# A change to a kernel

A Trainium2 kernel in raw Bass. Each change is traced through the code before it is run; then its result is given, and at the end why.

## The inputs

From the reference program:

~~~python
kernel_name = 'mk_conv_preact_d4_conv_nchw64_r2_c9aec5'
~~~

The reference program's inputs, by name, type and shape:

~~~text
x: float32 [4, 32, 96, 96]
L0_conv_w_qkv: float32 [96, 32]
L0_conv_rel_h: float32 [1, 14, 1, 4]
L0_conv_rel_w: float32 [1, 1, 14, 4]
L1_conv_W_ih: float32 [512, 32]
L1_conv_W_hh: float32 [512, 128]
L1_conv_b_ih: float32 [512]
L1_conv_b_hh: float32 [512]
L1_conv_W_lin: float32 [32, 128]
L1_conv_b_lin: float32 [32]
L2_conv_p_w: float32 [18, 32, 3, 3]
L2_conv_p_b: float32 [18]
L2_conv_m_w: float32 [9, 32, 3, 3]
L2_conv_m_b: float32 [9]
L2_conv_conv_w: float32 [32, 32, 3, 3]
L3_conv_M: float32 [8, 8]
~~~

## The kernel

This version passes the check below. Parts that the changes do not touch are left out, as marked.

~~~python
import itertools
from contextlib import ExitStack
import concourse.bass as bass
from concourse import mybir
F32 = mybir.dt.float32
BF16 = mybir.dt.bfloat16
I32 = mybir.dt.int32
U32 = mybir.dt.uint32
ALU = mybir.AluOpType
ACT = mybir.ActivationFunctionType
AX = mybir.AxisListType
P = 128
B, C, H, W = 4, 32, 96, 96
J = 4
R = H // J
HALO = 3
XR = R + 2 * HALO
GN_EPS = 1e-5
BLOCK = 8
WIN = BLOCK + 2 * HALO
HEADS = 4
D = C // HEADS
NB = 6
KEYS = WIN * WIN
HKEYS = KEYS // 2
HWIN = WIN // 2
QS = BLOCK * BLOCK
SCOLS = NB * BLOCK + 2 * HALO
NTERM = 6
ROWS = NTERM * 2 * D
NT = R // BLOCK
NG = 2 * NT
NU = NG * J
KR = 4
SLOTS = (3, 2, 2, 2)
# ... lines 36 to 39 left out
HID = 128
CHUNKS = ((0, 8), (8, 24), (24, 48), (48, 96))
CHUNK = max(b - a for a, b in CHUNKS)
LIN = 8
# ... lines 44 to 46 left out
HIST = 16
NTAP = 9
PADW = W + 2
NOFF = 2 * NTAP
NOUT = NOFF + NTAP
BLK = 32
NCOL = W // BLK
TROWS = R + 2
NROWS = TROWS + 1
# ... lines 56 to 58 left out
OFFSET_ROWS = ((4, 8, 8, 4), (8, 8, 8), (8, 8, 8), (8, 8, 8))
CHUNK_OF = [(p, sum(rows[:m]), rows[m]) for p, rows in enumerate(OFFSET_ROWS) for m in range(len(rows))]
CHUNKS_UPTO = [sum(len(rows) for rows in OFFSET_ROWS[:p]) for p in range(B + 1)]
UNITS = R * NCOL
UNIT_AT = [(n, u) for n, (_, _, rows) in enumerate(CHUNK_OF) for u in range(rows * NCOL)]
GUNITS = NCOL
NGRP = UNITS // GUNITS
GN = GUNITS * BLK
ADDS = 2
NADD = NGRP // ADDS
SLOTS2 = 4
RING = 6
# ... lines 71 to 77 stand in the diff
NPAIR = W // PAIR
FIRST = 4
HALVES = ((0, FIRST), (FIRST, NPAIR))
USES = ((("q", 0), ("o", 0), ("o", 1)), (("k", 0), ("k", 1)), (("v", 0), ("v", 1)), (("v", 2),))
# ... lines 82 to 84 left out
    kind, i = USES[b][s]
    of = {"q": G + 2, "k": G + 2, "v": G + 1, "o": G - 1}[kind]
# ... lines 87 to 105 left out
MISC = misc_order()
# ... lines 107 to 116 left out
    due, done = [], 0
    for n, upto in stages:
        due += [PARTS * done + PARTS * (upto - done) * (i + 1) // n for i in range(n)]
        done = upto
    return due
def first_point(due, units):
    return next(i for i, n in enumerate(due) if n >= PARTS * units)
def convolution_points(due):
    convolve_at, add_at = [], []
    for k in range(B * NGRP):
        at = first_point(due, GUNITS * (k + 1)) + 2
        if k % ADDS == 0 and k:
            at = max(at, add_at[-1] + 1)
        convolve_at.append(at)
        if k % ADDS == ADDS - 1:
            add_at.append(at + 2)
    return convolve_at, add_at
# ... lines 134 to 181 stand in the diff
    w_q, w_k, w_v, rel, head_mask, head_rows, ones_rows = l0
    w_ih, w_hh, b_ih, b_hh, w_lin, b_lin = l1
# ... lines 184 to 189 stand in the diff
    ctx = ExitStack()
    with ctx:
        def sb(name, shape, dt=F32, where=ctx):
            return where.enter_context(nc.sbuf_tensor(name, shape, dt))
        def sem(name):
            return ctx.enter_context(nc.semaphore(name))
        x = sb("x", [P, B, XR, W])
        ident = sb("ident", [P, P])
# ... lines 198 to 204 left out
        wa = sb("wa", [P, 4 * HID], BF16)
        wb = sb("wb", [P, 4 * HID], BF16)
        bw = sb("bw", [P, 4 * HID], BF16)
        blin = sb("blin", [P, 1])
        wout = sb("wout", [P, NTAP, J * C])
        obias = sb("obias", [P, 1])
# ... lines 211 to 216 stand in the diff
        var = sb("var", [P, 1])
        std = sb("std", [P, 1])
# ... lines 219 to 255 left out
            sig = sb("sig", [HID, 3, W], where=a1)
            gc = sb("gc", [HID, 2, W], where=a1)
            prod = sb("prod", [HID, 2, W], where=a1)
            tcell = sb("tcell", [HID, W], where=a1)
            hist = sb("hist", [HID, HIST, W], where=a1)
            ones = sb("ones", [96, 2 * W], BF16, where=a1)
            whh = sb("whh", [HID, 4 * HID], where=a1)
            wlin = sb("wlin", [HID, C], where=a1)
        with ExitStack() as a2:
            near = sb("near", [P, NROWS, PADW + 1], where=a2)
# ... lines 266 to 276 left out
            mask = sb("mask", [P, CH, NTAP], where=a2)
            mx0 = sb("mx0", [P, CH, NTAP], where=a2)
            mx1 = sb("mx1", [P, CH, NTAP], where=a2)
# ... lines 280 to 295 stand in the diff
        bank = [bank0[:, :]] + [gates_all[:, 512 * i:512 * (i + 1)] for i in range(4)] + [b[:, :] for b in last]
        out_ps = [bank[0][:, ADDS * GN * i:ADDS * GN * (i + 1)] for i in range(2)]
        mean_ps = bank[0][:, 2 * ADDS * GN:2 * ADDS * GN + 1]
# ... lines 299 to 304 left out
        gate = [bank[1 + n][:, 0:2 * W] for n in range(4)]
        warm_ps = bank[7][:, 0:2 * W]
        weight_ps = bank[5][:, 0:GUNITS * NTAP * 4]
        sum_ps = bank[5][:, GUNITS * NTAP * 4:GUNITS * NTAP * 4 + NTAP * C].rearrange("p (n c) -> p n c", c=C)
        lin_ps = [bank[5 if p == 0 else 7][:, 0:LIN * R] for p in range(B)]
        turn_ps = bank[1:5]
# ... lines 311 to 318 stand in the diff
        later_in = sem("later_in")
# ... lines 320 to 377 left out
        if_act = sem("if_act")
# ... lines 379 to 381 left out
        o_act = sem("o_act")
# ... lines 383 to 395 left out
        tab_stored = sem("tab_stored")
        off_done = sem("off_done")
        off_out = sem("off_out")
        raw_done = sem("raw_done")
        mask_done = sem("mask_done")
        chain = sem("chain")
# ... lines 402 to 407 left out
        samp_turned = sem("samp_turned")
        convolved = sem("convolved")
        rows_added = sem("rows_added")
        dense_consts_in = sem("dense_consts_in")
# ... lines 412 to 420 stand in the diff
        dense_read = sem("dense_read")
        dense_summed = sem("dense_summed")
# ... lines 423 to 428 left out
        MATH = 21
# ... lines 430 to 432 left out
        def wait(eng, s, value):
            if value > 0:
                eng.wait_ge(s, value)
        def windows_of(strip_rows):
            (part, parts), (row, rows), (col, _) = strip_rows.ap
# ... lines 438 to 443 stand in the diff
            def load_x(p):
                for i in range(3):
                    rows = slice((0, 11, 19)[i], (11, 19, XR)[i])
                    sp.dma_start(x[:, p, rows, :], x_in[p, :, rows, :]).then_inc(x_loaded[p][i], 16)
# ... lines 448 to 505 left out
            def sequence_parts(p):
# ... lines 507 to 509 left out
                for k, (first, last) in enumerate(CHUNKS):
                    n = len(CHUNKS) * p + k
                    sp.wait_ge(part_ready, n + 1)
                    sp.dma_start(x_parts[:, :, first:last, :], part[:, :, 0:last - first, :]).then_inc(parts_out, 16)
                    sp.wait_ge(parts_out, 16 * (n + 1))
# ... lines 515 to 520 stand in the diff
                sp.dma_start(x[C:P, p, HALO - 1, :], x[0:P - C, p, HALO + R - 1, :]).then_inc(halo_in, 16)
                sp.dma_start(x[0:P - C, p, HALO + R, :], x[C:P, p, HALO, :]).then_inc(halo_in, 16)
                sp.dma_start(cw[:, :, :].rearrange("p t o -> p (t o)"), conv_w).then_inc(taps_in, 16)
                sp.dma_start(base[:, :, :].rearrange("p u n -> p (u n)"), pix_base).then_inc(base_in, 16)
                rows_of = tables[p].rearrange("(s j r) k -> s j r k", s=PADW, j=J)
                for a, b, copies in TSTORES:
# ... lines 527 to 540 stand in the diff
                    sp.dma_start(out[p, :, BS * r:BS * (r + 1), :], image(p)[:, BS * r:BS * (r + 1), :]).then_inc(out_stored, 16)
            load_x(0)
            for dst, src in ((trows[:, :], tile_rows), (ccols[:, :], cell_cols)):
                sp.dma_start(dst, src).then_inc(dense_consts_in, 16)
# ... lines 545 to 549 left out
            for p in range(B):
                attention(p)
                sequence_parts(p)
                if p == 0:
# ... lines 554 to 560 stand in the diff
        @block.gpsimd
        def _(pool):
            n = 0
            def then(ins):
                nonlocal n
                ins.then_inc(pool_step, 1)
                n += 1
                pool.wait_ge(pool_step, n)
# ... lines 569 to 626 left out
        def _(act):
# ... lines 628 to 742 left out
            def lstm(p):
                def cast_part(k, i):
# ... lines 745 to 750 left out
                    act.activation(part[:, i, 0:T], xn[:, 0:T], ACT.Copy).then_inc(part_cast, 1)
                normalise()
                if p == 0:
                    act.wait_ge(later_in, 16 * 4)
# ... lines 755 to 760 stand in the diff
                    if p == 0:
                        act.wait_ge(f_done, tt + 1)
                        act.activation(sig[:, 0, :], gate[0][:, h:h + W], ACT.Sigmoid).then_inc(f_act, 1)
                        act.wait_ge(g_done, tt + 1)
                        act.activation(gc[:, 0, :], gate[1][:, h:h + W], ACT.Tanh).then_inc(g_act, 1)
                        act.wait_ge(i_done, tt + 1)
                        act.activation(sig[:, 1, :], gate[2][:, late:late + W], ACT.Sigmoid).then_inc(i_act, 1)
                        act.wait_ge(o_done, tt + 1)
# ... lines 769 to 785 stand in the diff
                                   bias=shift[:, p % 2, 2:3], scale=rstd[:, p % 2, 2:3]).then_inc(near_ready, 1)
                def copy_rows(i):
                    rows = TURNS[i]
                    act.wait_ge(tab_turned, len(TURNS) * p + i + 1)
                    act.activation(tab[:, :, rows[0]:rows[-1] + 1, :].rearrange("p j r k -> p r j k"),
                                   turn_ps[i % 4][0:PADW, 0:2 * P * len(rows)].rearrange("p (r j k) -> p r j k", j=J, k=2 * C),
                                   ACT.Copy).then_inc(tab_copied, 1)
# ... lines 793 to 810 left out
                for i in range(EARLY):
# ... lines 812 to 823 stand in the diff
                    wait(act, row_turned, n - 1)
                    rows = x[:, p, HALO + BS * r:HALO + BS * (r + 1), :].rearrange("p h (c w) -> p c h w", w=PAIR)
                    act.activation(xr[:, r % 2].rearrange("p c (h w) -> p c h w", w=PAIR), rows, ACT.Identity,
                                   bias=shift[:, p % 2, 3:4], scale=rstd[:, p % 2, 3:4]).then_inc(row_normed, 1)
                def evacuate(r):
                    n = NT * p + r
                    act.wait_ge(row_turned, n + 1)
                    wait(act, row_multiplied, n - 1)
                    for i, (a, b) in enumerate(HALVES):
                        act.activation(xt[:, r % 2, a:b, :], t_ps[i][:, 0:P * (b - a)].rearrange("p (c n) -> p c n", n=P),
# ... lines 834 to 880 stand in the diff
            gn_count = 0
# ... lines 882 to 907 left out
            def record(p, kind, k, pixels):
                nonlocal records_made
                to = conv_stats[:, p, 6 * k:6 * k + 6] if kind == 3 else stats[:, p % 2, kind, 6 * k:6 * k + 6]
# ... lines 911 to 922 stand in the diff
                    ins.then_inc(dense_chain, 1)
                    k += 1
                    dve.wait_ge(dense_chain, k)
                if d == 0:
                    dve.wait_ge(dense_consts_in, 32)
                then(dve.tensor_scalar(cell[:, :, :], left, float(CELL + 1), None, ALU.is_ge))
                for a in range(2, CELLS):
                    then(dve.scalar_tensor_tensor(out=cell[:, :, :], in0=left, scalar=float(CELL * a + 1), in1=cell[:, :, :],
# ... lines 931 to 939 stand in the diff
                then(dve.scalar_tensor_tensor(out=hat, in0=hat, scalar=-1.0, in1=hat, op0=ALU.mult, op1=ALU.max))
                then(dve.tensor_scalar(hat, hat, -1.0, 1.0, ALU.mult, ALU.add))
                then(dve.scalar_tensor_tensor(out=hat, in0=hat, scalar=0.0, in1=mask[:, here, :].rearrange("p u n -> p (u n)").unsqueeze(2).to_broadcast(
# ... lines 943 to 957 stand in the diff
                g = ORDINAL[uu]
                slot, (chunk, at) = g % RING, UNIT_AT[uu]
                if uu % GUNITS == 0:
                    wait(dve, weighted, 2 * g)
# ... lines 962 to 971 left out
            def add_corners(uu):
# ... lines 973 to 977 left out
                dve.tensor_tensor(sum_ps, sum_ps, got[:, slot, :, 2 * C:3 * C], ALU.add).then_inc(corners_added, 1)
                dve.wait_ge(corners_added, 2 * g + 1)
                dve.tensor_tensor(sum_ps, sum_ps, got[:, slot, :, C:2 * C], ALU.add).then_inc(corners_added, 1)
            def turn(uu):
# ... lines 982 to 988 stand in the diff
                    wait(dve, samp_turned, uu)
                    dve.tensor_tensor(samp[:, :, :], sum_ps, got[:, g % RING, :, 0:C], ALU.add).then_inc(reduced, 1)
                    dve.wait_ge(reduced, g + 1)
                    of = samp[:, :, :]
# ... lines 993 to 995 left out
            def add_rows(n):
                p, k = n // NADD, n % NADD
                dve.wait_ge(convolved, ADDS * (n + 1))
                rows = image(p)[:, ADDS * k:ADDS * (k + 1), :].rearrange("p h w -> p (h w)")
                dve.tensor_tensor(rows, out_ps[n % 2], rows, ALU.add).then_inc(rows_added, 1)
                dve.wait_ge(rows_added, n + 1)
                record(p, 3, k, rows)
            def point():
# ... lines 1004 to 1011 stand in the diff
                        weigh(parts_done // PARTS)
# ... lines 1013 to 1023 left out
            def attention(p):
# ... lines 1025 to 1085 left out
                def add_attention(G, i):
# ... lines 1087 to 1097 left out
                    if G % 2 == 1 and i == 1:
                        dve.wait_ge(x_added, n + 1)
                        for k in range(2):
                            half = top + BLOCK // 2 * k
                            record(p, 1, 2 * (G // 2) + k, image(p)[:, half:half + BLOCK // 2, :].rearrange("p h w -> p (h w)"))
# ... lines 1103 to 1108 stand in the diff
                    dve.wait_ge(x_loaded[p][i // 2], 16)
                    record(p, 0, i, image(p)[:, 4 * i:4 * i + 4, :].rearrange("p h w -> p (h w)"))
# ... lines 1111 to 1180 left out
                        load_strip(G + 3)
# ... lines 1182 to 1187 stand in the diff
                    if k >= 1:
                        dve.wait_ge(parts_out, 16 * n)
                    dve.tensor_scalar(xn[:, 0:last - first], image(p).rearrange("p f t -> p t f")[:, first:last, :],
                                      mean[:, p % 2, 1:2], rstd[:, p % 2, 1:2], ALU.subtract, ALU.mult).then_inc(y_ready, 1)
# ... lines 1192 to 1219 left out
                for t in range(W):
# ... lines 1221 to 1239 left out
                    for k, at in ((2, 1), (3, 9)):
                        if t == at:
                            columns(k)
                        if t == at + 2:
# ... lines 1244 to 1250 stand in the diff
                dve.tensor_scalar(x[0:C, p, HALO - 1, :], x[0:C, p, HALO - 1, :], 0.0, mean[0:C, p % 2, 2:3],
                                  ALU.mult, ALU.add).then_inc(near_pads, 1)
                dve.tensor_scalar(x[P - C:P, p, HALO + R:HALO + R + 2, :], x[P - C:P, p, HALO + R:HALO + R + 2, :], 0.0,
# ... lines 1254 to 1263 left out
            def pixel_math(n):
# ... lines 1265 to 1267 left out
                def then(ins):
                    nonlocal k
                    ins.then_inc(chain, 1)
                    k += 1
                    dve.wait_ge(chain, k)
# ... lines 1273 to 1298 left out
                for q, (mxq, fy) in enumerate(((mx0, rest), (mx0, frac), (mx1, rest), (mx1, frac))):
                    dve.tensor_tensor(weight[:, n % SLOTS2, 0:N, :, q], mxq[:, 0:N, :], fy[:, 0:N, NTAP:NOFF], ALU.mult).then_inc(chain, 1)
# ... lines 1301 to 1308 stand in the diff
            def transform(p):
                def add(r):
# ... lines 1311 to 1334 left out
        @block.tensor
        def _(pe):
# ... lines 1337 to 1343 stand in the diff
                pe.wait_ge(gn_aggr, i + 1)
                pe.matmul(mean_ps, quart[:, :], mv[:, 0:1], start=True, stop=True).then_inc(gn_mean, 1)
# ... lines 1346 to 1348 left out
            def convolve(k):
                n = k // ADDS
                pe.wait_ge(samp_turned, GUNITS * (k + 1))
                if k % ADDS == 0:
                    wait(pe, rows_added, n)
                at = GN * (k % ADDS)
# ... lines 1355 to 1390 stand in the diff
                point_count += 1
                while fills_done < FILL_AT[i]:
# ... lines 1393 to 1549 left out
            def lstm(p):
                def both_inputs(first):
# ... lines 1552 to 1554 left out
                    wait(pe, o_act, W * p + first)
# ... lines 1556 to 1571 stand in the diff
                def inputs(first, last, gates):
                    for k, (begin, _) in enumerate(CHUNKS):
# ... lines 1574 to 1611 left out
                if p == 0:
                    pe.wait_ge(weights_ready, 1)
# ... lines 1614 to 1619 stand in the diff
                else:
                    both_inputs(0)
                for t in range(W):
# ... lines 1623 to 1633 left out
                    if t % LIN == 0 and t > 0:
# ... lines 1635 to 1641 stand in the diff
                def turn(i):
# ... lines 1643 to 1650 left out
                def offsets(n):
# ... lines 1652 to 1655 left out
                    for half in range(2):
                        wait(pe, off_out, 2 * (n - 1) + half + 1)
                        for tap in range(NTAP):
                            top = first + rows // 2 * half + tap // 3
                            mm = pe.matmul(off_ps[half][:, 0:rows // 2 * W], cw[:, tap, :],
                                           near[:, top:top + rows // 2, tap % 3:tap % 3 + W], start=(tap == 0), stop=(tap == NTAP - 1))
# ... lines 1662 to 1679 stand in the diff
                    pe.wait_ge(row_normed, n + 1)
                    wait(pe, turned_out, 2 * n)
# ... lines 1682 to 1685 left out
                def multiply(r):
# ... lines 1687 to 1689 left out
                    for c in range(NPAIR):
                        i = c // FIRST
                        mm = pe.matmul(o_ps[i][:, P * (c - FIRST * i):P * (c - FIRST * i + 1)], xt[:, r % 2, c, :], kron[:, :],
# ... lines 1693 to 1699 stand in the diff
                        turn(r + 1)
# ... lines 1701 to 1707 left out
            for p in range(B):
# ... lines 1709 to 1715 stand in the diff
            transform(2)
            points(REST[1])
# ... lines 1718 to 1728 left out
        return nc.dram_tensor(name, array.shape, mybir.dt.from_np(array.dtype), kind="ExternalInput").ap()
# ... lines 1730 to 1754 left out
        rows = np.zeros((96, 4 * HID), np.float32)
        rows[0] = rows[32] = rows[64] = b
# ... lines 1757 to 1762 left out
    bias = np.zeros((J, BLK), np.float32)
# ... lines 1764 to 1785 left out
~~~

## The check

Each version is built for the chip and then run in the instruction-level simulator with its race detector on. The run must end, and the outputs must be finite and agree with the reference within bounds. A version can fail by a data race, a semaphore race, a deadlock, NaN or inf, wrong values, a read of memory that it has not written, or a refusal by the build. The simulator fills memory that was never written with NaN and refuses most reads of bytes that still belong to an earlier tile.

## Change 1, to the kernel above

~~~diff
--- before.py
+++ after.py
@@ -71,7 +71,7 @@
 TURNS = [(r, r + 1) for r in range(1, R + 2, 2)] + [(0,)]
 NEAR_ROWS = ((0, 9), (9, 17), (17, NROWS))
 NEAR_FOR = [next(n + 1 for n, (_, b) in enumerate(NEAR_ROWS) if max(rows) < b) for rows in TURNS]
-EARLY = 4
+EARLY = 8
 TSTORES = ((1, 9, 4), (9, 17, 8), (17, 25, 12), (25, 27, 13), (0, 1, 14))
 BS = 8
 PAIR = 2 * BS
@@ -134,48 +134,63 @@
 PARTS = 3
 TABLE_POINTS = 4
 FLUSH = 8
-ATTENDED = (0, 28, 95, 167)
+ATTENDED = (0, 28, 96, 167)
 STEPPED = (0, 59, 127, 199)
-PREPARED = (0, 66, 138, 210)
+PREPARED = (0, 68, 138, 210)
 SHARED = (213, 216, 230)
 REST = (10, 58 + FLUSH)
 DUE = due_parts()
 CONVOLVE_AT, ADD_AT = convolution_points(DUE)
 LAST = B - 1
-DENSE_GROUPS = (8, 15, 22)
-DENSE = {UNITS * LAST + GUNITS * k + i: GUNITS * d + i for d, k in enumerate(DENSE_GROUPS) for i in range(GUNITS)}
+DENSE_GROUPS = tuple((p, 20) for p in range(LAST)) + ((LAST, 8), (LAST, 15), (LAST, 22))
+DENSE = {UNITS * p + GUNITS * k + i: GUNITS * d + i for d, (p, k) in enumerate(DENSE_GROUPS) for i in range(GUNITS)}
+DENSE_UNIT = {v: uu for uu, v in DENSE.items()}
 GATHERED = [uu for uu in range(B * UNITS) if uu not in DENSE]
 ORDINAL = {uu: g for g, uu in enumerate(GATHERED)}
 DUNITS = len(DENSE)
+GSTEPS = GUNITS * NTAP
+LSTEPS = GSTEPS * LAST
 DSTEPS = DUNITS * NTAP
 CELLS = 4
 CELL = W // CELLS
 FINE = CELL + 1
 KTILES = H // 32
-FINES = ((0, 13), (13, FINE))
+HALF = C // 2 * FINE
+PIECES = 2 * KTILES
 TAPS3 = NTAP // 3
+HATS = 3
+SPREADS = 2
+SAMPLES = 2 * GUNITS
+LATER_HATS = sum(p == LAST for p, _ in DENSE_GROUPS) - 1
+LOCATIONS = GUNITS * NTAP * CELLS
 FAR = 1000.0
-def band_rows(t):
-    at = 32 * t
-    while at < 32 * (t + 1):
-        j = at // R
-        upto = min(R * (j + 1), 32 * (t + 1))
-        yield at - 32 * t, upto - 32 * t, j, at - R * j + 1
-        at = upto
+FIRST_PIECE = 14
+FIRST_HAT = 8
+def pieces_upto(t):
+    n = t - FIRST_PIECE + 1
+    return min(max(4 * (n // 2) + 3 * (n % 2), 0), PIECES * GSTEPS)
+def step_points():
+    sums = []
+    for s in range(GSTEPS):
+        half = [next(t for t in range(W) if pieces_upto(t) >= PIECES * s + KTILES * (h + 1)) for h in range(2)]
+        sums += [half[0] + 1, half[1] + 1, half[1] + 2]
+    hats = [FIRST_HAT + NTAP * n + i for n in range(3 * GUNITS) for i in range(2 * KTILES)]
+    return sums, hats
+SUM_AT, HAT_AT = step_points()
 def dense_points(due):
     resting = len(due) - REST[1] - (NT + 1) - REST[0]
     points = [*range(resting, resting + REST[0]), *range(resting + REST[0] + NT + 1, len(due))]
-    steps, done, last = [0] * len(due), 0, -1
-    for k in DENSE_GROUPS:
+    steps, done, last = [LSTEPS] * len(due), LSTEPS, -1
+    for k in (k for p, k in DENSE_GROUPS if p == LAST):
         usable = [i for i in points if i > last and due[i - 1] < PARTS * (UNITS * LAST + GUNITS * k + 1)]
         for m, i in enumerate(usable):
-            steps[i] = done + GUNITS * NTAP * (m + 1) // len(usable)
-        done += GUNITS * NTAP
+            steps[i] = done + GSTEPS * (m + 1) // len(usable)
+        done += GSTEPS
         last = usable[-1]
     for i in range(1, len(due)):
         steps[i] = max(steps[i], steps[i - 1])
     held = steps[resting + REST[0] - 1]
-    ahead = [min(n + 2, held if i < resting + REST[0] + NT + 1 else DSTEPS) if n else 0 for i, n in enumerate(steps)]
+    ahead = [min(n + 2, held if i < resting + REST[0] + NT + 1 else DSTEPS) if n > LSTEPS else LSTEPS for i, n in enumerate(steps)]
     return steps, ahead, held
 DENSE_AT, FILL_AT, DENSE_HELD = dense_points(DUE)
 def network(nc, x_in, l0, l1, l2, l3, out):
@@ -184,6 +199,8 @@
     conv_w, out_bias, pix_base, out_w, identity, quarter, tile_rows, cell_cols = l2
     m_left, m_right, same_block = l3
     tables = [nc.dram_tensor(f"sample_table{p}", [TABLE, 2 * C], F32, kind="Internal").ap() for p in range(B)]
+    planes = [nc.dram_tensor(f"planes{p}", [C, H, PADW + 1], F32, kind="Internal").ap() for p in range(B)]
+    locations = [nc.dram_tensor(f"locations{d}", [LOCATIONS, P], F32, kind="Internal").ap() for d in range(len(DENSE_GROUPS))]
     k_parts = nc.dram_tensor("k_parts", [2, P, NTERM, NB * KEYS], BF16, kind="Internal").ap()
     q_parts = nc.dram_tensor("q_parts", [2, P, NTERM, NB * 2 * QS], BF16, kind="Internal").ap()
     x_parts = nc.dram_tensor("x_parts", [P, 3, W, R], BF16, kind="Internal").ap()
@@ -211,6 +228,8 @@
         kron = sb("kron", [P, P])
         trows = sb("trows", [P, KTILES])
         ccols = sb("ccols", [P, FINE])
+        first_hat = sb("first_hat", [P, GUNITS, NTAP, FINE])
+        located = sb("located", [LOCATIONS, 1 + LATER_HATS, P])
         eps = sb("eps", [P, 1])
         mv = sb("mv", [P, 2])
         dev = sb("dev", [P, 1])
@@ -280,16 +299,19 @@
             cell = sb("cell", [P, GUNITS, NTAP], where=a2)
             other = sb("other", [P, GUNITS, NTAP], where=a2)
             inner = sb("inner", [P, GUNITS, NTAP], where=a2)
-            cell_rows = sb("cell_rows", [P, DUNITS, NTAP, CELLS], where=a2)
-            col_hat = sb("col_hat", [P, DUNITS, NTAP, FINE], where=a2)
+            cell_rows = sb("cell_rows", [P, 1 + LATER_HATS, GUNITS, NTAP, CELLS], where=a2)
         with ExitStack() as a3:
             xr = sb("xr", [P, 2, NPAIR, P], where=a3)
             xt = sb("xt", [P, 2, NPAIR, P], where=a3)
-            cells = sb("cells", [P, KTILES, FINE, C], where=a3)
-            row_hat = sb("row_hat", [P, 2, KTILES, NTAP, P], where=a3)
-            spanned = sb("spanned", [P, FINE, C], where=a3)
-            broad = sb("broad", [P, 2, TAPS3 * CELLS, 32], where=a3)
-            dsamp = sb("dsamp", [P, DUNITS, NTAP, C], where=a3)
+        with ExitStack() as a4:
+            sb("steps_below", [P, 10440], where=a4)
+            cells = sb("cells", [P, KTILES, C, FINE], where=a4)
+            row_hat = sb("row_hat", [P, HATS, KTILES, TAPS3, P], where=a4)
+            sb("maths_below", [P, 929], where=a4)
+            spread = sb("spread", [P, SPREADS, NTAP, P], where=a4)
+            spanned = sb("spanned", [P, C, FINE], where=a4)
+            dsamp = sb("dsamp", [P, SAMPLES, NTAP, C], where=a4)
+            later_hat = sb("later_hat", [P, LATER_HATS, GUNITS, NTAP, FINE], where=a4)
         bank0 = ctx.enter_context(nc.psum_tensor("bank0", [P, 512], F32))
         gates_all = ctx.enter_context(nc.psum_tensor("gates", [P, 2048], F32))
         last = [ctx.enter_context(nc.psum_tensor(f"bank{i}", [P, 512], F32)) for i in range(5, 8)]
@@ -311,8 +333,11 @@
         off_ps = bank[6:8]
         t_ps = bank[1:3]
         o_ps = bank[3:5]
+        both_gate = [bank[1][:, 0:2 * W], bank[2][:, 0:2 * W], bank[2][:, 2 * W:4 * W], bank[3][:, 0:2 * W]]
+        both_if = bank[2][:, 0:4 * W].rearrange("p (g m) -> p g m", g=2)
         dense_ps = (bank[1:3], bank[3:5])
-        spread_ps = bank[6:8]
+        step_dense_ps = (bank[4], bank[6])
+        located_ps = bank[1]
         x_loaded = [[sem(f"x_loaded{p}{i}") for i in range(3)] for p in range(B)]
         quart_in = sem("quart_in")
         consts_in = sem("consts_in")
@@ -412,9 +437,11 @@
         cells_in = sem("cells_in")
         dense_chain = sem("dense_chain")
         dense_ready = sem("dense_ready")
-        rows_broad = sem("rows_broad")
-        rows_spread = sem("rows_spread")
-        spread_read = sem("spread_read")
+        plane_stored = sem("plane_stored")
+        rows_turned = sem("rows_turned")
+        rows_copied = sem("rows_copied")
+        rows_stored = sem("rows_stored")
+        spread_in = [sem(f"spread_in{i}") for i in range(SPREADS)]
         hat_begun = sem("hat_begun")
         hat_ready = sem("hat_ready")
         dense_filled = sem("dense_filled")
@@ -438,6 +465,13 @@
             return bass.AP(strip_rows.tensor, strip_rows.offset, [[part, parts], [BLOCK * col, NB], [row, rows], [col, WIN]])
         def image(p):
             return x[:, p, HALO:HALO + R, :]
+        def hats_of(d):
+            late = d - LAST
+            return first_hat if late <= 0 else later_hat[:, late - 1]
+        def sums_of(s, h):
+            return (step_dense_ps[h] if s < LSTEPS else dense_ps[s % 2][h])[:, 0:HALF]
+        def groups_of(p):
+            return [d for d, (of, _) in enumerate(DENSE_GROUPS) if of == p]
         block = ctx.enter_context(nc.Block())
         @block.sync
         def _(sp):
@@ -515,6 +549,8 @@
                     for row, piece in enumerate((0, 1, 2, 0)):
                         sp.dma_start(xs[C * row:C * (row + 1), :, first:last, :].rearrange("c j t f -> c j (t f)"),
                                      x_parts[:, piece, first:last, :].rearrange("(j c) t f -> c j (t f)", j=J)).then_inc(xs_in[k], 16)
+                    if k == 1 and p > 0:
+                        load_cells(p - 1)
             def prepare(p):
                 sp.wait_ge(lin_added, W // LIN * (p + 1))
                 wait(sp, tab_stored, 16 * len(TSTORES) * p)
@@ -527,14 +563,18 @@
                     sp.wait_ge(tab_copied, len(TURNS) * p + copies)
                     sp.dma_start(rows_of[:, :, a:b, :].rearrange("s j r k -> s j (r k)"),
                                  tab[:, :, a:b, :].rearrange("s j r k -> s j (r k)")).then_inc(tab_stored, 16)
-            def load_cells():
-                sp.wait_ge(tab_stored, 16 * len(TSTORES) * B)
-                pixels = tables[LAST].rearrange("(s j r) k -> j r s k", s=PADW, j=J)
+                sp.dma_start(planes[p].rearrange("c (j r) s -> j c (r s)", j=J), near[:, 1:1 + R, :].rearrange("p r s -> p (r s)")).then_inc(
+                    plane_stored, 16)
+                for i, d in enumerate(groups_of(p)):
+                    sp.wait_ge(rows_copied, d + 1)
+                    sp.dma_start(locations[d], located[:, i, :]).then_inc(rows_stored, 16)
+            def load_cells(p):
+                sp.wait_ge(plane_stored, 16 * (p + 1))
                 for t in range(KTILES):
                     for a in range(CELLS):
-                        for first, last, j, r in band_rows(t):
-                            sp.dma_start(cells[32 * a + first:32 * a + last, t],
-                                         pixels[j, r:r + last - first, CELL * a + 1:CELL * a + 1 + FINE, 0:C]).then_inc(cells_in, 16)
+                        sp.dma_start(cells[32 * a:32 * (a + 1), t],
+                                     planes[p][:, 32 * t:32 * (t + 1), CELL * a + 1:CELL * a + 1 + FINE].rearrange("c y f -> y c f")).then_inc(
+                                         cells_in, 16)
             def store_rows(p):
                 for r in range(NT):
                     sp.wait_ge(row_added, 2 * (NT * p + r + 1))
@@ -554,7 +594,7 @@
                     for later in range(1, B):
                         load_x(later)
                 prepare(p)
-            load_cells()
+            load_cells(LAST)
             for p in range(B):
                 store_rows(p)
             sp.wait_ge(out_stored, 16 * NT * B)
@@ -755,6 +795,10 @@
                 for k in range(2):
                     for i in range(2):
                         cast_part(k, i)
+                hats_done = 0
+                if p > 0:
+                    for v in range(GUNITS * (p - 1), GUNITS * (p - 1) + SPREADS):
+                        load_spread(v)
                 for t in range(W):
                     tt = W * p + t
                     h, late = W * (t % 2), W * ((t + 1) % 2)
@@ -769,17 +813,20 @@
                         act.activation(sig[:, 2, :], gate[3][:, late:late + W], ACT.Sigmoid).then_inc(o_act, 1)
                     else:
                         act.wait_ge(g_done, tt + 1)
-                        act.activation(gc[:, 0, :], gate[0][:, h:h + W], ACT.Tanh)
+                        act.activation(gc[:, 0, :], both_gate[0][:, h:h + W], ACT.Tanh)
                         act.wait_ge(if_done, tt - W + 1)
-                        act.activation(sig[:, 0:2, :], gates_all[:, 512:1536].rearrange("p (g m) -> p g m", g=2)[:, :, h:h + W],
-                                       ACT.Sigmoid).then_inc(if_act, 1)
+                        act.activation(sig[:, 0:2, :], both_if[:, :, h:h + W], ACT.Sigmoid).then_inc(if_act, 1)
                         act.wait_ge(o_done, tt + 1)
-                        act.activation(sig[:, 2, :], gate[3][:, h:h + W], ACT.Sigmoid).then_inc(o_act, 1)
+                        act.activation(sig[:, 2, :], both_gate[3][:, h:h + W], ACT.Sigmoid).then_inc(o_act, 1)
                     act.wait_ge(cell_done, tt + 1)
                     act.activation(tcell[:, :], gc[:, 1, :], ACT.Tanh).then_inc(tanh_done, 1)
                     for k, at in ((2, 2), (3, 10)):
                         if t in (at, at + 2):
                             cast_part(k, (t - at) // 2)
+                    while p > 0 and hats_done < len(HAT_AT) and HAT_AT[hats_done] <= t:
+                        n, i = hats_done // (2 * KTILES), hats_done % (2 * KTILES)
+                        row_hat_part(3 * GUNITS * (p - 1) + n, i, GUNITS * p)
+                        hats_done += 1
             def prepare(p):
                 def near_rows(a, b):
                     act.activation(near[:, a:b, 1:1 + W], x[:, p, HALO - 1 + a:HALO - 1 + b, :], ACT.Identity,
@@ -812,12 +859,16 @@
                     copy_rows(i)
                 offsets(CHUNKS_UPTO[p])
                 for i in range(EARLY, len(TURNS)):
-                    if i == 9:
+                    copy_rows(i)
+                    if i == 11:
                         masks(CHUNKS_UPTO[p])
-                    copy_rows(i)
                 for n in range(CHUNKS_UPTO[p] + 1, CHUNKS_UPTO[p + 1]):
                     offsets(n)
                     masks(n)
+                for i, d in enumerate(groups_of(p)):
+                    act.wait_ge(rows_turned, d + 1)
+                    wait(act, rows_stored, 16 * d if i == 0 else 0)
+                    act.activation(located[:, i, :], located_ps[0:LOCATIONS, P * i:P * (i + 1)], ACT.Copy).then_inc(rows_copied, 1)
             def transform(p):
                 def normed(r):
                     n = NT * p + r
@@ -834,47 +885,53 @@
                                        ACT.Copy).then_inc(turned_out, 1)
                 normalise()
                 act.wait_ge(tab_stored, 16 * len(TSTORES) * B)
+                act.wait_ge(plane_stored, 16 * B)
                 for r in range(NT):
                     normed(r)
                 for r in range(NT):
                     evacuate(r)
-            def broaden(n):
+            def load_spread(v):
+                d, u = v // GUNITS, v % GUNITS
+                act.wait_ge(rows_stored, 16 * (d + 1))
+                wait(act, hat_begun, 3 * KTILES * (v - SPREADS + 1))
+                rows = locations[d].rearrange("(u n a) s -> u a n s", u=GUNITS, a=CELLS)
+                for a in range(CELLS):
+                    act.dma_start(spread[32 * a:32 * (a + 1), v % SPREADS], rows[u, a].unsqueeze(0).to_broadcast([32, NTAP, P])).then_inc(
+                        spread_in[v % SPREADS], 16)
+            def row_hat_part(n, i, units):
                 v, h = n // 3, n % 3
-                if v % GUNITS == 0 and h == 0:
-                    act.wait_ge(dense_ready, v // GUNITS + 1)
-                wait(act, rows_spread, n - 1)
-                act.activation(broad[:, n % 2], cell_rows[:, v, TAPS3 * h:TAPS3 * (h + 1), :].rearrange("p n a -> p (n a)").unsqueeze(2).to_broadcast(
-                    [P, TAPS3 * CELLS, 32]), ACT.Copy).then_inc(rows_broad, 1)
-            def row_hats(v):
-                wait(act, dense_filled, NTAP * (v - 1))
-                for h in range(3):
-                    n = 3 * v + h
-                    if n == 0:
-                        broaden(0)
-                    if n + 1 < 3 * DUNITS:
-                        broaden(n + 1)
-                    act.wait_ge(rows_spread, n + 1)
-                    to = [row_hat[:, v % 2, t, TAPS3 * h:TAPS3 * (h + 1), :].rearrange("p n s -> p (n s)") for t in range(KTILES)]
-                    for t in range(KTILES):
-                        ins = act.activation(to[t], spread_ps[n % 2][:, 0:TAPS3 * P], ACT.Abs, bias=trows[:, t:t + 1]).then_inc(hat_begun, 1)
-                    act.wait_ge(hat_begun, KTILES * (n + 1))
-                    act.sem_inc(spread_read, 1)
-                    for t in range(KTILES):
-                        act.activation(to[t], to[t], ACT.Relu, bias=ccols[:, 0:1], scale=-1.0).then_inc(hat_ready, 1)
+                t = i % KTILES
+                to = row_hat[:, n % HATS, t].rearrange("p n s -> p (n s)")
+                if i == 0:
+                    act.wait_ge(spread_in[v % SPREADS], 16 * CELLS * (v // SPREADS + 1))
+                    wait(act, dense_filled, 2 * TAPS3 * (n - HATS + 1))
+                if i < KTILES:
+                    of = spread[:, v % SPREADS, TAPS3 * h:TAPS3 * (h + 1), :].rearrange("p n s -> p (n s)")
+                    act.activation(to, of, ACT.Abs, bias=trows[:, t:t + 1]).then_inc(hat_begun, 1)
+                    return
+                act.wait_ge(hat_begun, KTILES * n + t + 1)
+                act.activation(to, to, ACT.Relu, bias=ccols[:, 0:1], scale=-1.0).then_inc(hat_ready, 1)
+                if (h, i) == (2, 2 * KTILES - 1) and v + SPREADS < units:
+                    load_spread(v + SPREADS)
+            def row_hats(n):
+                for i in range(2 * KTILES):
+                    row_hat_part(n, i, DUNITS)
             for p in range(B):
                 attention(p)
                 lstm(p)
                 prepare(p)
-            act.wait_ge(tab_stored, 16 * len(TSTORES) * B)
-            act.wait_ge(chain, MATH * len(CHUNK_OF))
-            act.wait_ge(dense_consts_in, 32)
-            row_hats(0)
+            begin = GUNITS * LAST
+            for later in range(begin, begin + SPREADS):
+                load_spread(later)
+            for n in range(3 * begin, 3 * begin + HATS):
+                row_hats(n)
             transform(0)
             transform(1)
-            row_hats(1)
+            for n in range(3 * begin + HATS, 3 * begin + 5):
+                row_hats(n)
             transform(2)
-            for later in range(2, DUNITS):
-                row_hats(later)
+            for n in range(3 * begin + 5, 3 * DUNITS):
+                row_hats(n)
             transform(3)
         @block.vector
         def _(dve):
@@ -911,12 +968,12 @@
                 dve.bn_stats(to, pixels).then_inc(stats_done, 1)
                 records_made += 1
             def dense_positions(d):
-                u = GUNITS * DENSE_GROUPS[d]
-                n = next(n for n, (p, first, rows) in enumerate(CHUNK_OF) if p == LAST and NCOL * first <= u < NCOL * (first + rows))
+                of, u = DENSE_GROUPS[d][0], GUNITS * DENSE_GROUPS[d][1]
+                n = next(n for n, (p, first, rows) in enumerate(CHUNK_OF) if p == of and NCOL * first <= u < NCOL * (first + rows))
                 here = slice(u - NCOL * CHUNK_OF[n][1], u - NCOL * CHUNK_OF[n][1] + GUNITS)
                 py, px = pos[:, here, 0:NTAP], pos[:, here, NTAP:NOFF]
                 left = flo[:, here, NTAP:NOFF]
-                units = slice(GUNITS * d, GUNITS * (d + 1))
+                i = d - groups_of(of)[0]
                 k = 16 * d
                 def then(ins):
                     nonlocal k
@@ -931,9 +988,9 @@
                                                   op0=ALU.is_ge, op1=ALU.add))
                 for a in range(CELLS):
                     then(dve.tensor_scalar(other[:, :, :], cell[:, :, :], float(a), FAR, ALU.not_equal, ALU.mult))
-                    then(dve.tensor_tensor(cell_rows[:, units, :, a], other[:, :, :], py, ALU.add))
+                    then(dve.tensor_tensor(cell_rows[:, i, :, :, a], other[:, :, :], py, ALU.add))
                 then(dve.scalar_tensor_tensor(out=inner[:, :, :], in0=cell[:, :, :], scalar=float(-CELL), in1=px, op0=ALU.mult, op1=ALU.add))
-                hat = col_hat[:, units].rearrange("p u n f -> p (u n) f")
+                hat = hats_of(d).rearrange("p u n f -> p (u n) f")
                 then(dve.tensor_tensor(hat, ccols[:, :].unsqueeze(1).to_broadcast([P, GUNITS * NTAP, FINE]),
                                        inner[:, :, :].rearrange("p u n -> p (u n)").unsqueeze(2).to_broadcast([P, GUNITS * NTAP, FINE]),
                                        ALU.subtract))
@@ -943,15 +1000,19 @@
                     [P, GUNITS * NTAP, FINE]), op0=ALU.max, op1=ALU.mult))
                 assert k == 16 * (d + 1)
                 dve.sem_inc(dense_ready, 1)
-            def dense_sum(s):
+            def dense_sum(s, h):
                 v, n = s // NTAP, s % NTAP
-                dve.wait_ge(dense_filled, s + 1)
-                wait(dve, dense_summed, s)
-                for h, (a, b) in enumerate(FINES):
-                    dve.tensor_tensor(spanned[:, a:b, :], dense_ps[s % 2][h][:, 0:C * (b - a)].rearrange("p (f c) -> p f c", c=C),
-                                      col_hat[:, v, n, a:b].unsqueeze(2).to_broadcast([P, b - a, C]), ALU.mult).then_inc(dense_read, 1)
+                d, u = v // GUNITS, v % GUNITS
+                if h < 2:
+                    dve.wait_ge(dense_filled, 2 * s + h + 1)
+                    wait(dve, dense_summed, s)
+                    dve.tensor_tensor(spanned[:, C // 2 * h:C // 2 * (h + 1), :], sums_of(s, h).rearrange("p (c f) -> p c f", f=FINE),
+                                      hats_of(d)[:, u, n, :].unsqueeze(1).to_broadcast([P, C // 2, FINE]), ALU.mult).then_inc(dense_read, 1)
+                    return
                 dve.wait_ge(dense_read, 2 * s + 2)
-                dve.tensor_reduce(dsamp[:, v, n, :], spanned[:, :, :].rearrange("p f c -> p c f"), AX.X, ALU.add).then_inc(dense_summed, 1)
+                if n == 0 and v >= SAMPLES:
+                    dve.wait_ge(samp_turned, DENSE_UNIT[v - SAMPLES] + 1)
+                dve.tensor_reduce(dsamp[:, v % SAMPLES, n, :], spanned[:, :, :], AX.X, ALU.add).then_inc(dense_summed, 1)
             def weigh(uu):
                 if uu in DENSE:
                     return
@@ -982,7 +1043,7 @@
                 k, i = uu // GUNITS, uu % GUNITS
                 if uu in DENSE:
                     dve.wait_ge(dense_summed, NTAP * (DENSE[uu] + 1))
-                    of = dsamp[:, DENSE[uu]]
+                    of = dsamp[:, DENSE[uu] % SAMPLES]
                 else:
                     g = ORDINAL[uu]
                     dve.wait_ge(corners_added, 2 * g + 2)
@@ -1004,8 +1065,8 @@
                 nonlocal point_count, parts_done, adds_done, dense_done
                 i = point_count
                 point_count += 1
-                while dense_done < DENSE_AT[i]:
-                    dense_sum(dense_done)
+                while 3 * LSTEPS <= dense_done < 3 * DENSE_AT[i]:
+                    dense_sum(dense_done // 3, dense_done % 3)
                     dense_done += 1
                 while parts_done < DUE[i]:
                     if parts_done % PARTS == 0:
@@ -1103,6 +1164,7 @@
                 if p == 0:
                     dve.memset(pv_ps[:, :], 0.0).then_inc(pv_zero, 1)
                 wait(dve, tab_stored, 16 * len(TSTORES) * p)
+                wait(dve, plane_stored, 16 * p)
                 dve.memset(strip[:, 0, :, 0:HALO], 0.0).then_inc(edges_zero, 1)
                 dve.memset(strip[:, 1, :, SCOLS - HALO:SCOLS], 0.0).then_inc(edges_zero, 1)
                 for i in range(6):
@@ -1182,6 +1244,7 @@
                 for i in range(2):
                     add_attention(NG - 1, i)
             def lstm(p):
+                nonlocal dense_done
                 def columns(k):
                     first, last = CHUNKS[k]
                     n = len(CHUNKS) * p + k
@@ -1244,7 +1307,13 @@
                             rest_part(k)
                         if t == at + 4:
                             last_part(k)
+                    while p > 0 and dense_done < 3 * GSTEPS * p and SUM_AT[dense_done - 3 * GSTEPS * (p - 1)] <= t:
+                        dense_sum(dense_done // 3, dense_done % 3)
+                        dense_done += 1
                     point()
+                while dense_done < 3 * GSTEPS * p:
+                    dense_sum(dense_done // 3, dense_done % 3)
+                    dense_done += 1
                 add_linear(W // LIN - 1)
             def prepare(p):
                 combine(p, 2, 6)
@@ -1301,8 +1370,8 @@
                     k += 1
                 dve.wait_ge(index_ready, n + 1)
                 dve.sem_inc(chain, (n + 1) * MATH - k - 1)
-                for d, group in enumerate(DENSE_GROUPS):
-                    if p == LAST and first <= GUNITS * group < first + N:
+                for d in groups_of(p):
+                    if first <= GUNITS * DENSE_GROUPS[d][1] < first + N:
                         dense_positions(d)
                 dve.sem_inc(chain, 1)
                 dve.wait_ge(chain, (n + 1) * MATH)
@@ -1337,7 +1406,7 @@
             gn_count = 0
             point_count = 0
             groups_done = 0
-            fills_done = 0
+            fills_done = LSTEPS
             def combine():
                 nonlocal gn_count
                 i = gn_count
@@ -1355,36 +1424,27 @@
                 for tap in range(NTAP):
                     mm = pe.matmul(out_ps[n % 2][:, at:at + GN], wout[:, tap, :], turned[:, k % 2, tap, :], start=(tap == 0), stop=(tap == NTAP - 1))
                 mm.then_inc(convolved, 1)
-            def spread_rows(v):
-                if v == 0:
-                    pe.wait_ge(off_out, 2 * len(CHUNK_OF))
-                for h in range(3):
-                    spread_third(v, h)
-            def spread_third(v, h):
-                n = 3 * v + h
-                pe.wait_ge(rows_broad, n + 1)
-                wait(pe, spread_read, n - 1)
-                for i in range(TAPS3):
-                    mm = pe.transpose(spread_ps[n % 2][:, P * i:P * (i + 1)],
-                                      broad[:, n % 2, CELLS * i:CELLS * (i + 1), :].rearrange("p a y -> p (a y)"), ident[:, :])
-                mm.then_inc(rows_spread, 1)
+            def dense_piece(s, h, t):
+                v, n = s // NTAP, s % NTAP
+                late = s >= LSTEPS
+                if (h, t) == (0, 0):
+                    if s % GSTEPS == 0:
+                        pe.wait_ge(cells_in, 16 * KTILES * CELLS * min(v // GUNITS + 1, B))
+                    pe.wait_ge(hat_ready, KTILES * (3 * v + n // TAPS3 + 1))
+                if t == 0:
+                    wait(pe, dense_read, 2 * (s - (2 if late and s >= LSTEPS + 2 else 1)) + h + 1)
+                mm = pe.matmul(sums_of(s, h), row_hat[:, 3 * v % HATS + n // TAPS3, t, n % TAPS3, :],
+                               cells[:, t, C // 2 * h:C // 2 * (h + 1), :].rearrange("p c f -> p (c f)"), start=(t == 0), stop=(t == KTILES - 1))
+                if t == KTILES - 1:
+                    mm.then_inc(dense_filled, 1)
             def dense_fill(s):
-                v, n = s // NTAP, s % NTAP
-                if n % 3 == 0 and v + 1 < DUNITS:
-                    spread_third(v + 1, n // 3)
-                if s == 0:
-                    pe.wait_ge(cells_in, 16 * CELLS * sum(1 for t in range(KTILES) for _ in band_rows(t)))
-                if s in (0, DENSE_HELD):
-                    transformed = 2 if s == 0 else 3
+                if s in (LSTEPS, DENSE_HELD):
+                    transformed = 2 if s == LSTEPS else 3
                     pe.wait_ge(turned_out, 2 * NT * transformed)
                     pe.wait_ge(row_added, 2 * NT * transformed)
-                pe.wait_ge(hat_ready, KTILES * (3 * v + n // TAPS3 + 1))
-                wait(pe, dense_read, 2 * (s - 1))
-                for t in range(KTILES):
-                    for h, (a, b) in enumerate(FINES):
-                        mm = pe.matmul(dense_ps[s % 2][h][:, 0:C * (b - a)], row_hat[:, v % 2, t, n, :],
-                                       cells[:, t, a:b, :].rearrange("p f c -> p (f c)"), start=(t == 0), stop=(t == KTILES - 1))
-                mm.then_inc(dense_filled, 1)
+                for h in range(2):
+                    for t in range(KTILES):
+                        dense_piece(s, h, t)
             def point():
                 nonlocal point_count, groups_done, fills_done
                 i = point_count
@@ -1556,16 +1616,16 @@
                     xin = xs[:, :, first:first + 2, :].rearrange("p j t f -> p t j f")
                     for n, g in enumerate(BOTH_GATE_OF):
                         w = slice(HID * g, HID * (g + 1))
-                        pe.matmul(gate[n], wa[:, w], xin, start=True, stop=False, skip_group_check=True)
-                        pe.matmul(gate[n], wb[:, w], xin, start=False, stop=False, skip_group_check=True)
-                        mm = pe.matmul(gate[n], bw[0:96, w], ones[0:96, :], start=False, stop=(first == 0), skip_group_check=True)
+                        pe.matmul(both_gate[n], wa[:, w], xin, start=True, stop=False, skip_group_check=True)
+                        pe.matmul(both_gate[n], wb[:, w], xin, start=False, stop=False, skip_group_check=True)
+                        mm = pe.matmul(both_gate[n], bw[0:96, w], ones[0:96, :], start=False, stop=(first == 0), skip_group_check=True)
                         if first == 0 and n != 1:
                             mm.then_inc((g_done, None, if_done, o_done)[n], 1)
                 def both_recurrence(t):
                     pe.wait_ge(hid_done, W * p + t)
                     h = W * (t % 2)
                     for n, g in enumerate(BOTH_GATE_OF):
-                        mm = pe.matmul(gate[n][:, h:h + W], whh[:, HID * g:HID * (g + 1)], hist[:, (t - 1) % HIST, :], start=False, stop=True,
+                        mm = pe.matmul(both_gate[n][:, h:h + W], whh[:, HID * g:HID * (g + 1)], hist[:, (t - 1) % HIST, :], start=False, stop=True,
                                        skip_group_check=True)
                         if n != 1:
                             mm.then_inc((g_done, None, if_done, o_done)[n], 1)
@@ -1614,6 +1674,7 @@
                     pe.wait_ge(later_in, 16 * 4)
                 pe.wait_ge(bias_ones, p + 1)
                 pe.wait_ge(steps_in, 32 * (p + 1))
+                pieces_done = 0
                 if p == 0:
                     inputs(0, 2, (0, 1))
                     inputs(0, 1, (2, 3))
@@ -1635,7 +1696,12 @@
                         linear(t // LIN - 1)
                     elif p == 0 and t < W - 1:
                         keep_warm()
+                    while p > 0 and pieces_done < pieces_upto(t):
+                        s, at = GSTEPS * (p - 1) + pieces_done // PIECES, pieces_done % PIECES
+                        dense_piece(s, at // KTILES, at % KTILES)
+                        pieces_done += 1
                     point()
+                assert p == 0 or pieces_done == PIECES * GSTEPS
                 pe.wait_ge(hid_done, W * (p + 1))
                 linear(W // LIN - 1)
             def prepare(p):
@@ -1662,18 +1728,23 @@
                         mm.then_inc(off_done, 1)
                         point()
                 combine()
+                wait(pe, dense_read, 2 * GSTEPS * p)
                 for i in range(EARLY):
                     turn(i)
                 point()
                 offsets(CHUNKS_UPTO[p])
                 for i in range(EARLY, len(TURNS)):
                     turn(i)
-                    if i % 4 == 3:
+                    if i in (9, 11):
                         point()
                 point()
                 for n in range(CHUNKS_UPTO[p] + 1, CHUNKS_UPTO[p + 1]):
                     offsets(n)
                 pe.wait_ge(tab_copied, len(TURNS) * (p + 1))
+                for i, d in enumerate(groups_of(p)):
+                    pe.wait_ge(dense_ready, d + 1)
+                    pe.transpose(located_ps[0:LOCATIONS, P * i:P * (i + 1)], cell_rows[:, i].rearrange("p u n a -> p (u n a)"),
+                                 ident[:, :]).then_inc(rows_turned, 1)
             def transform(p):
                 def turn(r):
                     n = NT * p + r
@@ -1693,7 +1764,8 @@
                                        start=True, stop=True)
                     mm.then_inc(row_multiplied, 1)
                 combine()
-                wait(pe, dense_read, 2 * fills_done)
+                if fills_done > LSTEPS:
+                    pe.wait_ge(dense_read, 2 * fills_done)
                 turn(0)
                 for r in range(NT):
                     if r + 1 < NT:
@@ -1709,7 +1781,6 @@
                 attention(p)
                 lstm(p)
                 prepare(p)
-            spread_rows(0)
             transform(0)
             transform(1)
             points(REST[0])
~~~

### Trace

1. The hunks, in the diff's order.
- Constants: `EARLY` becomes 8. `DENSE_GROUPS` becomes six (image, group) pairs, with `SUM_AT`, `HAT_AT` and `pieces_upto` added.
- DRAM: `planes` and `locations`. SBUF: `first_hat`, `located`, and an overlay `a4` for cells, hats, spread and dsamp.
- PSUM: `both_gate` on banks 1, 2, 2, 3; `both_if`; `step_dense_ps` on banks 4 and 6; `located_ps` on bank 1.
- Semaphores: `plane_stored`, `rows_turned`, `rows_copied`, `rows_stored`, `spread_in[2]`.
- SP: stores planes and locations, and loads cells per image.
- ACT: reads the new gate views, copies locations, loads spread by DMA, and makes row hats inside lstm.
- DVE: `dense_sum` splits in three and runs inside lstm for p > 0.
- PE: `dense_piece` in lstm, location transposes in prepare, moved gates, changed points.

2. Counts. R = 24, NCOL = 3, so UNITS = 72, GUNITS = 3 and NGRP = 24. GSTEPS = 27, LSTEPS = 81, DUNITS = 18, PIECES = 6. `pieces_upto(95)` has n = 82, giving 4·41 = 164, capped at 6·27 = 162. Hence `assert p == 0 or pieces_done == PIECES * GSTEPS` holds. `SUM_AT` may name t = 96, and the trailing `while` in DVE's lstm drains that. `HAT_AT` ends at 8 + 9·8 + 5 = 85, below 96.

3. Do dense matmuls fit a bank? HALF = 16·25 = 400 fp32, under 512. `dense_piece` keeps h in separate banks and accumulates t = 0, 1, 2 with `start=(t == 0)`. For p = 1 the banks are 4 and 6. Bank 4 formerly held `gate[3]`, now used only at p = 0, and `lin_ps` for p > 0 is bank 7. Recurrence matmuls between pieces write banks 1 to 3, so they leave the bits of banks 4 and 6 alone.

4. Row-hat reuse: three slots, each a third of a unit. The write for n waits `dense_filled >= 2*TAPS3*(n-HATS+1)`. For n = 3 that is 6, which is three steps with two increments each: exactly the readers of third 0. The read slot `3 * v % HATS + n // TAPS3` is 0, 1 or 2, matching `n % HATS`. That reuse closes.

5. Sum order. PE reuses a step bank after `dense_read >= 2*(s-1)+h+1`; for s = 1, h = 0 that is 1, the first half of step 0. In the late phase the parity banks use s-2, so s = 83 waits on 163, the first half of step 81. Prepare waits `dense_read, 2 * GSTEPS * p` (54 at p = 1) before `turn` and `offsets` reuse banks 4 and 6. These counts agree.

6. dsamp has six slots. Unit v waits `samp_turned >= DENSE_UNIT[v-6]+1` before overwriting. For v = 6 the dependency is unit 0, at sample unit 60. Whether every turn comes early enough depends on points partly left out, so no deadlock is claimed.

7. Shared gate bank. `both_gate[1]` is `bank[2][:, 0:192]` and `both_gate[2]` is `bank[2][:, 192:384]`, where they formerly had separate banks. Does this preserve accumulation? `both_inputs(first)` runs n = 0, 1, 2, 3. At n = 1, `wa` with `start=True`, `wb` and the bias fill columns 0 to 191 and set their bits. At n = 2, `pe.matmul(both_gate[n], wa[:, w], xin, start=True, ...)` starts in the same bank on all 128 partitions. The Trainium skill's PSUM page says that a first matmul clears the written bits of the whole 2 KiB bank on every quadrant it writes, leaving data in place. The bits of columns 0 to 191 are therefore clear.

8. Following that through p = 1. At t = 0 the pair is read without recurrence, and the data are still right. At t = 1, h = 96, `both_recurrence` issues n = 1 with `start=False` into columns 96 to 191. Their bits are clear, so `whh·hist` overwrites the input sum and bias. Gate n = 2 keeps its bits and adds properly. At `first = 2` the same clearing occurs before the recurrences at t = 2 and t = 3. Every step from t = 1 to t = 95 loses the input part of one of the two gates under `both_if`. `skip_group_check=True` asks for the group check to be skipped. ACT then applies Sigmoid to a finite but wrong sum. The cell, hidden state and linear output of images 1 to 3 follow it.

9. Is there a repair nearby, such as a memset, a re-arming start, or one start over both gates? None stands in the hunk: all four gates start separately, and the recurrence never restores the lost input. The ordering is otherwise sound: `if_done` is raised by n = 2, after n = 1 on PE, whose matmuls complete in program order. The bank is read only after that increment.

10. `rows_stored`. For the last image SP issues three location stores as `rows_copied` reaches 4, 5 and 6. ACT's `load_spread(9)` waits `rows_stored >= 64`, while stores 4 and 5 may already be in flight. The skill's DMA page says that two DMAs in flight on one semaphore can fill a count early. Three images of one store each leave 48, so the missing 16 can mix increments. This is a real suspicion of a semaphore race; it occurs after the last prepare, and whether same-queue stores are treated as ordered here is not settled by the printed lines.

11. Location transpose: fp32 [128, 108] into [108, 128], with three at 128 columns each in bank 1. `tab_copied` precedes them, so `turn_ps` reads are over. `located` is refilled after `rows_stored >= 16*d`. For d = 3 the earlier total is 48. That closes.

12. Overlays. `a4` places cells 10440 floats up, above `xr` and `xt` at 3072 floats. The extents of a1 and a2 are left out, so neither overlap nor total can be formed.

13. Weighing. The lost gate input occurs on every schedule from image 1, t = 1, and gives finite errors. The `rows_stored` sharing is the rival and could be reported before outputs are compared, but depends on how in-flight stores are judged. The forecast is wrong values caused by the second start in bank 2.

Verdict before the run: it gives wrong values (chance of passing: 14 in 100).

### Result

The version failed with a data race.

~~~text
PsumBankConflict: PSUM bank conflict (core 0): Activation READ(gates) and the earlier PE WRITE(gates) both use PSUM bank 1, partitions 0-31, and nothing orders them: the earlier instruction is PE instruction #13308 and engine Activation is only synchronized with PE instructions through #13307.
Prior Instruction I-45676 :  PE Matmult wait:S[dense_ready]>=5 out=[dt.float32@gates_set+128:[[2048, 108], [1, 128]]] in=[dt.float32@ident_set:[[128, 128], [1, 128]], dt.float32@cell_rows_set+108:[[324, 128], [1, 108]]] start_tensor_calc=True stop_tensor_calc=True is_transpose=True tile_size=(128, 128) tile_position=(0, 0)  update:S[rows_turned]++1
Current Instruction I-15784 : ACT Activation wait:S[rows_stored]>=48 out=[dt.float32@located_set:[[384, 108], [1, 128]]] in=[dt.float32@gates_set:[[2048, 108], [1, 128]], 0, 1, 0] func=ActivationFunctionType.Copy  update:S[rows_copied]++1
~~~

## Trying a fix

The message sets PE's transpose behind `dense_ready>=5`, columns 128 to 255 of bank 1, against ACT's copy of columns 0 to 127; its `rows_stored>=48` marks d = 3. Image 3 has three groups in `located_ps`. The new loop in ACT's `prepare` waits `rows_turned` for `d + 1` = 4, so it reads the bank while PE writes group 4; disjoint columns do not help. ACT has to wait for the last transpose, 6. Waiting there needs no second bank and no new semaphore. Two related slips of sharing are mended: `load_spread(9)` waits `rows_stored` 64 while stores 4 and 5 may add to it (step 10), so it now counts all three, 96; and the second `start=True` in bank 2 clears the bits of `both_gate[1]` (steps 7 and 8), so gate 2 now relies on gate 1's clear.

~~~diff
--- before.py
+++ after.py
@@ -867,5 +867,5 @@
                     masks(n)
                 for i, d in enumerate(groups_of(p)):
-                    act.wait_ge(rows_turned, d + 1)
+                    act.wait_ge(rows_turned, groups_of(p)[-1] + 1)
                     wait(act, rows_stored, 16 * d if i == 0 else 0)
                     act.activation(located[:, i, :], located_ps[0:LOCATIONS, P * i:P * (i + 1)], ACT.Copy).then_inc(rows_copied, 1)
@@ -893,5 +893,5 @@
             def load_spread(v):
                 d, u = v // GUNITS, v % GUNITS
-                act.wait_ge(rows_stored, 16 * (d + 1))
+                act.wait_ge(rows_stored, 16 * (groups_of(DENSE_GROUPS[d][0])[-1] + 1))
                 wait(act, hat_begun, 3 * KTILES * (v - SPREADS + 1))
                 rows = locations[d].rearrange("(u n a) s -> u a n s", u=GUNITS, a=CELLS)
@@ -1617,5 +1617,5 @@
                     for n, g in enumerate(BOTH_GATE_OF):
                         w = slice(HID * g, HID * (g + 1))
-                        pe.matmul(both_gate[n], wa[:, w], xin, start=True, stop=False, skip_group_check=True)
+                        pe.matmul(both_gate[n], wa[:, w], xin, start=(n != 2), stop=False, skip_group_check=True)
                         pe.matmul(both_gate[n], wb[:, w], xin, start=False, stop=False, skip_group_check=True)
                         mm = pe.matmul(both_gate[n], bw[0:96, w], ones[0:96, :], start=False, stop=(first == 0), skip_group_check=True)
~~~

All three transposes finish before the first copy, and no transpose waits on a copy, so no cycle arises. For images 0 to 2 both new counts equal the old ones; for image 3 they are 6 and 96, both reached. Gate 2's first matmul finds its bits cleared by gate 1's start and overwrites. The risk is a later fault in the late dense phase or its overlays, whose extents rest on left-out lines. Passing is somewhat likelier than not. Chance of passing: 57 in 100.

The patched version passed the check.

The run confirms that the bank conflict is gone. It was not run on a chip, and no run tested the other two hunks alone. The patch cures the fault, but no longer lets image 3's first copies and stores come before the later transposes. "ACT has to wait for the last transpose" is too strong: PE could instead wait on `rows_copied` before each later transpose, or each location could have its own bank.

## Why change 1 failed

The skill's page on PSUM decides the case: two engines collide by bank and 32-partition quadrant, even when their columns are disjoint. Before the change, the spread rows alternated between two banks, `spread_ps[n % 2]`, and PE waited on `spread_read` before reusing one. A chip could be harmed too: when the accesses overlap in time, the page reports PSUM_COLLISION and wrong read data. How often they overlap was not run.

The trace in hindsight. Step 11 went wrong. It says "with three at 128 columns each in bank 1", then checks only that `turn_ps` reads are over and that `located` is free, and ends "That closes." Setting PE's loop, whose only wait is `dense_ready`, against ACT's `act.wait_ge(rows_turned, d + 1)` would have shown the later transposes unordered with the first copy.

Steps 7 and 8 describe a real second fault by the skill's rule on zero regions. The patched version has `start=(n != 2)`. No run shows its wrong values: the result reported is the race, so ranking it first in step 13 was an error too.

Step 10's suspicion of the shared `rows_stored` count is also sound. Between stores 3 to 5 SP waits only on `rows_copied`, not for a store to land, and sharing a queue orders no writes across DMA engines, so 64 can mix increments. The patched version waits for the image's last store, 96. No run of the failing version shows that race.

To carry over. When several PE results are packed into one PSUM bank and another engine copies them one by one, check that each copy and each later write to the same bank and quadrant are ordered, one way or the other; disjoint columns in the same bank and quadrant do not separate two engines.
